# A change to a kernel

A Trainium2 kernel in raw Bass. Each change is traced through the code before it is run; then its result is given, and at the end why.

## The kernel

This version passes the check below. Parts that the changes do not touch are left out, as marked.

~~~python
import concourse.bass as bass
from concourse import mybir
from contextlib import ExitStack
F32 = mybir.dt.float32
F32R = mybir.dt.float32r
I32 = mybir.dt.int32
ALU = mybir.AluOpType
ACT = mybir.ActivationFunctionType
AX = mybir.AxisListType
B, N, D = 64, 256, 192
H, DK = 12, 16
Q = 64
STRIDE = N // Q
G, GC = 2, D // 2
PR = H // 2
PG = PR // G
PC = 2 * DK
MAXREL = 32
T = B * Q
NT = T // 128
TOK = 2 * N
REL = 128
E, TOPK, I = 16, 4, 192
EP = E // 2
M1 = 6 * 128
CH = 512
NC = T // CH
ALPHA, LIMIT, EPS = 1.702, 7.0, 1e-5
SCALE = DK ** -0.5
class At:
    def __init__(self, c, r=None):
        self.c, self.r, self.par = c, r, c % 2
    def __add__(self, d):
        return At(self.c + d, self.r)
    @property
    def n(self):
        return self.c if self.r is None else 2 * self.r + self.c
    @property
    def half(self):
        return self.c // 2 if self.r is None else self.r + self.c // 2
    def on(self, n):
        return self.r is not None or 0 <= self.c < n
def wait(e, sem, value):
    if not isinstance(value, int) or value > 0:
        e.wait_ge(sem, value)
def sweep(e, n, body, lead=1, lag=1):
    rounds = (n - 3 - lead) // 2
    for c in range(-lead, 3):
        body(At(c))
    with e.Fori(0, rounds) as r:
        for p in range(2):
            body(At(3 + p, r))
    for c in range(3 + 2 * rounds, n + lag):
        body(At(c))
class Chain:
    def __init__(self, e, sem, per, k):
        self.e, self.sem, self.base, self.m = e, sem, per * k.n, 0
    def __call__(self, ins):
        self.m += 1
        ins.then_inc(self.sem, 1)
        self.e.wait_ge(self.sem, self.base + self.m)
def tile_of(hall, k):
    return hall[:, bass.ds(k.n * D, D)]
def pool_attention(nc, hall, ident, hmask, qmask, a):
    with ExitStack() as c:
        sb = lambda n, s, d=F32: c.enter_context(nc.sbuf_tensor(n, s, d))
        ps = lambda n, s: c.enter_context(nc.psum_tensor(n, s, F32))
        sem = lambda n: c.enter_context(nc.semaphore(n))
        x = sb("p_x", [GC, 2, G, TOK])
        wqkv = sb("p_wqkv", [GC, G, 3 * D])
        wproj = sb("p_wproj", [GC, G, D])
        bqk = sb("p_bqk", [GC, 2 * G])
        bv = sb("p_bv", [128, D])
        bproj = sb("p_bproj", [128, D])
        qmax = sb("p_qmax", [GC, G, 2, Q])
        qpad = sb("p_qpad", [GC, 2, G, 2, PG * 2 * Q])
        kT = sb("p_kT", [GC, 2, G, TOK])
        v = sb("p_v", [128, 2, 4, D])
        p = sb("p_p", [128, 2, PR, N])
        pT = sb("p_pT", [128, 2, PR * 2, 128])
        negmax = sb("p_negmax", [128, 2, PR])
        total = sb("p_total", [128, 2, PR])
        inv = sb("p_inv", [128, 2, PR])
        idle = sb("p_idle", [128, 2])
        osel = sb("p_osel", [GC, G * 2, Q])
        oT = sb("p_oT", [GC, G, 2 * Q])
        ringA = [ps(f"p_psA{n}", [128, 512]) for n in range(2)]
        scores = [ps(f"p_psS{n}", [128, 2, N]) for n in range(3)]
        ringT = [ps(f"p_psT{n}", [128, 4, 128]) for n in range(2)]
        psO = ps("p_psO", [128, 512])
        s_w = sem("p_weights")
        s_x = [sem(f"p_x_in{n}") for n in range(2)]
        s_qk = sem("p_qk_mm")
        s_v = sem("p_v_mm")
        s_qmax = sem("p_qmax_done")
        s_qpad = sem("p_qpad_done")
        s_kT = sem("p_kT_done")
        s_vsb = sem("p_v_done")
        s_s = sem("p_scores_mm")
        s_mx = sem("p_max_done")
        s_exp = sem("p_exp_done")
        s_inv = sem("p_inv_done")
        s_p = sem("p_probs_done")
        s_t = sem("p_transposed")
        s_ta = sem("p_pT_by_act")
        s_tv = sem("p_pT_by_dve")
        s_pv = sem("p_pv_mm")
        s_osel = sem("p_osel_half")
        s_oT = sem("p_oT_done")
        s_out = sem("p_out_mm")
        s_h = sem("p_h_done")
        with nc.Block() as block:
            @block.sync
            def _(sp):
                for dst, src in ((wqkv[:, :, :], a["wqkvT"]), (wproj[:, :, :], a["wprojT"]),
                                 (bqk[:, :], a["bqk"]), (bv[:, :], a["bv"]), (bproj[:, :], a["bproj"])):
                    sp.dma_start(dst, src).then_inc(s_w, 16)
                def load(k):
                    if not k.on(NT):
                        return
                    wait(sp, s_v, 2 * (k.n - 1))
                    sp.dma_start(x[:, k.par, :, :], a["xT"][:, :, bass.ds(k.n * TOK, TOK)])\
                      .then_inc(s_x[k.par], 16)
                sweep(sp, NT, load, lead=0, lag=0)
            @block.tensor
            def _(pe):
                pe.wait_ge(s_w, 5 * 16)
                def project_qk(k):
                    if not k.on(NT):
                        return
                    pe.wait_ge(s_x[k.par], 16 * (k.half + 1))
                    for n in range(4):
                        which, g = n // G, n % G
                        if n < 2:
                            wait(pe, s_vsb, 2 * (k.n - 1) + n + 1)
                        else:
                            pe.wait_ge(s_qmax, 2 * k.n + g + 1)
                        for h in range(G):
                            last = nc.tensor.matmul(
                                ringA[n % 2][0:GC, :], wqkv[:, h, which * D + g * GC:which * D + (g + 1) * GC],
                                x[:, k.par, h, :], start=h == 0, stop=h == G - 1)
                        last.then_inc(s_qk, 1)
                def project_v(k):
                    if not k.on(NT):
                        return
                    for t in range(4):
                        if t % 2 == 0:
                            pe.wait_ge(s_kT, 2 * k.n + t // 2 + 1)
                        for h in range(G):
                            last = nc.tensor.matmul(
                                ringA[t // 2][:, (t % 2) * D:(t % 2 + 1) * D],
                                x[:, k.par, h, t * 128:(t + 1) * 128], wqkv[:, h, 2 * D:3 * D],
                                start=h == 0, stop=h == G - 1)
                        if t % 2:
                            last.then_inc(s_v, 1)
                def score(k, b):
                    if not k.on(NT):
                        return
                    if b == 0:
                        pe.wait_ge(s_qpad, 4 * k.n + 4)
                        pe.wait_ge(s_kT, 2 * k.n + 2)
                    for j in range(PR):
                        if j % 2 == 0:
                            wait(pe, s_exp, 12 * k.n + 6 * (b - 1) + j + 2)
                        g, i = j // PG, j % PG
                        last = nc.tensor.matmul(
                            scores[j // 2][:, j % 2, :], qpad[:, k.par, g, b, i * 128:(i + 1) * 128],
                            kT[:, k.par, g, b * N:(b + 1) * N], start=True, stop=True)
                        if j % 2:
                            last.then_inc(s_s, 1)
                def weigh(k, b):
                    if not k.on(NT):
                        return
                    for u in range(3):
                        n = 3 * b + u
                        s, per, before = ((s_tv, 2, 0), (s_ta, 4, 0), (s_ta, 4, 1),
                                          (s_tv, 2, 1), (s_ta, 4, 2), (s_ta, 4, 3))[n]
                        wait(pe, s, per * k.n + before)
                        pe.wait_ge(s_p, 6 * k.n + n + 1)
                        for m in range(4):
# ... lines 181 to 184 left out
                    if b == 0:
                        wait(pe, s_h, k.n)
                    for j in range(PR):
                        if j % 2 == 0:
# ... lines 189 to 197 left out
                            last = nc.tensor.matmul(
                                psO[i * PC:(i + 1) * PC, (2 * g + b) * 128:(2 * g + b + 1) * 128],
                                v[:, k.par, 2 * b + kt, j * PC:(j + 1) * PC], pT[:, b, 2 * j + kt, :],
                                start=kt == 0, stop=kt == 1)
                    last.then_inc(s_pv, 1)
                def project_out(k):
                    if not k.on(NT):
                        return
                    pe.wait_ge(s_oT, k.n + 1)
                    for g in range(G):
                        last = nc.tensor.matmul(psO[:, 0:D], oT[:, g, :], wproj[:, g, :],
                                                start=g == 0, stop=g == G - 1)
                    last.then_inc(s_out, 1)
                def body(i):
                    score(i, 0)
                    project_qk(i + 1)
                    weigh(i + -1, 1)
                    score(i, 1)
                    project_out(i + -1)
                    project_v(i + 1)
                    weigh(i, 0)
                sweep(pe, NT, body)
            @block.scalar
            def _(act):
                act.wait_ge(s_w, 5 * 16)
                def exps(k, b):
                    if not k.on(NT):
                        return
                    for j in range(PR):
                        if j % 2 == 0:
                            act.wait_ge(s_mx, 6 * k.n + 3 * b + j // 2 + 1)
                        nc.scalar.activation(p[:, b, j, :], scores[j // 2][:, j % 2, :], ACT.Exp,
                                             bias=negmax[:, b, j:j + 1], scale=1.0,
                                             accum_out=total[:, b, j:j + 1]).then_inc(s_exp, 1)
                def copy_k(k):
                    if not k.on(NT):
                        return
                    for g in range(G):
                        act.wait_ge(s_qk, 4 * k.n + 2 + g + 1)
                        nc.scalar.activation(kT[:, k.par, g, :], ringA[g][0:GC, :], ACT.Identity,
                                             bias=bqk[:, G + g:G + g + 1]).then_inc(s_kT, 1)
                def copy_pT(k, b):
                    if not k.on(NT):
                        return
                    for u in (0, 2):
                        n = 3 * b + u
                        act.wait_ge(s_t, 6 * k.n + n + 1)
                        nc.scalar.activation(pT[:, b, 4 * u:4 * u + 4, :], ringT[n % 2][:, :, :],
                                             ACT.Copy).then_inc(s_ta, 1)
                def body(i):
                    exps(i, 0)
                    copy_k(i + 1)
                    copy_pT(i + -1, 1)
                    exps(i, 1)
                    copy_pT(i, 0)
                sweep(act, NT, body)
            @block.vector
            def _(dve):
                dve.wait_ge(s_w, 5 * 16)
                def pool_q(k):
                    if not k.on(NT):
                        return
                    for g in range(G):
                        dve.wait_ge(s_qk, 4 * k.n + g + 1)
                        nc.vector.tensor_reduce(
                            qmax[:, g, :, :],
                            ringA[g][0:GC, :].rearrange("p (b s w) -> p b w s", b=2, s=STRIDE),
                            AX.X, ALU.max).then_inc(s_qmax, 1)
                    for g in range(G):
                        dve.wait_ge(s_qmax, 2 * k.n + g + 1)
                        for b in range(2):
                            nc.vector.scalar_tensor_tensor(
                                out=qpad[:, k.par, g, b, :].rearrange("p (m w) -> p m w", w=Q),
                                in0=qmax[:, g, b, :].unsqueeze(1).broadcast_to([GC, 2 * PG, Q]),
                                scalar=bqk[:, g:g + 1], in1=qmask[:, :, :],
                                op0=ALU.add, op1=ALU.mult).then_inc(s_qpad, 1)
                def row_max(k, b):
                    if not k.on(NT):
                        return
                    for u in range(3):
                        dve.wait_ge(s_s, 6 * k.n + 3 * b + u + 1)
                        nc.vector.tensor_reduce(negmax[:, b, 2 * u:2 * u + 2], scores[u][:, :, :], AX.X,
                                                ALU.max, negate=True).then_inc(s_mx, 1)
                def invert(k, b):
                    if not k.on(NT):
                        return
                    dve.wait_ge(s_exp, 12 * k.n + 6 * b + 6)
                    nc.vector.reciprocal(inv[:, b, :], total[:, b, :]).then_inc(s_inv, 1)
                def copy_pT(k, b):
                    if not k.on(NT):
                        return
                    n = 3 * b + 1
                    dve.wait_ge(s_t, 6 * k.n + n + 1)
                    nc.vector.tensor_copy(pT[:, b, 4:8, :], ringT[n % 2][:, :, :]).then_inc(s_tv, 1)
                def select_heads(k):
                    if not k.on(NT):
                        return
                    dve.wait_ge(s_pv, 2 * k.n + 2)
                    o = psO[0:GC, :].rearrange("p (m h w) -> p m h w", h=2, w=Q)
                    nc.vector.tensor_scalar(osel[:, :, :], o[:, :, 0, :], hmask[:, 0:1], None, ALU.mult)\
                      .then_inc(s_osel, 1)
                    dve.wait_ge(s_osel, k.n + 1)
                    nc.vector.scalar_tensor_tensor(
                        out=oT[:, :, :].rearrange("p g (b w) -> p (g b) w", w=Q), in0=o[:, :, 1, :],
                        scalar=hmask[:, 1:2], in1=osel[:, :, :], op0=ALU.mult, op1=ALU.add).then_inc(s_oT, 1)
                def copy_out(k):
                    if not k.on(NT):
                        return
                    dve.wait_ge(s_out, k.n + 1)
                    nc.vector.tensor_tensor(tile_of(hall, k), psO[:, 0:D], bproj[:, :], ALU.add)\
                      .then_inc(s_h, 1)
                def copy_v(k):
                    if not k.on(NT):
                        return
                    for t in range(2):
                        dve.wait_ge(s_v, 2 * k.n + t + 1)
                        nc.vector.tensor_tensor(
                            v[:, k.par, 2 * t:2 * t + 2, :],
                            ringA[t][:, 0:2 * D].rearrange("p (m n) -> p m n", n=D),
                            bv[:, :].unsqueeze(1).broadcast_to([128, 2, D]), ALU.add).then_inc(s_vsb, 1)
                def body(i):
                    row_max(i, 0)
                    pool_q(i + 1)
                    invert(i, 0)
                    copy_pT(i + -1, 1)
                    select_heads(i + -1)
                    row_max(i, 1)
                    copy_out(i + -1)
                    copy_v(i + 1)
                    invert(i, 1)
                    copy_pT(i, 0)
                sweep(dve, NT, body)
            @block.gpsimd
            def _(pool):
                def body(k):
                    for b in range(2):
                        pool.wait_ge(s_inv, 2 * k.n + b + 1)
                        nc.gpsimd.tensor_tensor(idle[:, b:b + 1], inv[:, b, 0:1], inv[:, b, 0:1], ALU.mult)
                        for j in range(PR):
                            last = nc.gpsimd.tensor_scalar(p[:, b, j, :], p[:, b, j, :], inv[:, b, j:j + 1],
                                                           1.0, ALU.mult, ALU.mult)
                            if j % 2:
                                last.then_inc(s_p, 1)
                sweep(pool, NT, body, lead=0, lag=0)
def local_attention(nc, hall, tAh, tAl, tBs, wT, ident, hmask, qmask, scratch, a):
    with ExitStack() as c:
        sb = lambda n, s, d=F32: c.enter_context(nc.sbuf_tensor(n, s, d))
        ps = lambda n, s: c.enter_context(nc.psum_tensor(n, s, F32))
        sem = lambda n: c.enter_context(nc.semaphore(n))
        wqkv = sb("l_wqkv", [GC, G, 3 * D])
        wo = sb("l_wo", [GC, G, D])
        bqk = sb("l_bqk", [GC, 2 * G])
        bv = sb("l_bv", [128, D])
        bo = sb("l_bo", [128, D])
        tscale = sb("l_tscale", [128, D])
        gw = sb("l_gw", [128, 2, E])
        gb = sb("l_gb", [128, E])
        lower = sb("l_lower", [128, E, E], I32)
        b2 = sb("l_b2", [2 * E, D])
        mhalf = sb("l_minus_half", [128, 1])
        idle = sb("l_idle", [128, 3])
        stats = sb("l_stats", [128, 6])
        meanvar = sb("l_meanvar", [128, 2, 2])
        vareps = sb("l_vareps", [128, 2])
        rstd = sb("l_rstd", [128, 2])
        xn = sb("l_xn", [128, D])
        xnT = sb("l_xnT", [GC, G, 128])
        qpad = sb("l_qpad", [GC, G, 2, PG * 2 * Q])
# ... lines 366 to 398 left out
        ringA = [ps(f"l_psA{n}", [128, 512]) for n in range(2)]
# ... lines 400 to 403 left out
        s_w = sem("l_weights")
        s_zero = sem("l_gate_zeros")
# ... lines 406 to 458 left out
        loads = ((wqkv[:, :, :], a["awqkv"]), (wo[:, :, :], a["awo"]), (bqk[:, :], a["abqk"]),
                 (bv[:, :], a["abv"]), (bo[:, :], a["abo"]), (tscale[:, :], a["tscale"]),
                 (gw[:, 0, :], a["gwT"][0:128, :]), (gw[0:D - 128, 1, :], a["gwT"][128:D, :]),
                 (gb[:, :], a["gb"]), (lower[:, :, :], a["lower"]), (b2[:, :], a["b2dup"]),
                 (kr[:, 0, 0, Q:], a["relT"]), (kr[:, 0, 1, Q:], a["relT"]),
                 (kr[:, 1, 0, Q:], a["relT"]), (kr[:, 1, 1, Q:], a["relT"]))
        W_ALL = 16 * len(loads)
        with nc.Block() as block:
            @block.sync
            def _(sp):
                sp.wait_ge(s_zero, 1)
                for dst, src in loads:
                    sp.dma_start(dst, src).then_inc(s_w, 16)
                sp.wait_ge(s_w, W_ALL)
                def skew(k):
                    par = k.par
                    sp.wait_ge(s_sqa, 3 * k.n + 2)
                    sp.wait_ge(s_sqv, 3 * k.n + 2)
                    sp.dma_start(scratch[par, 0, :, :, :], sq[:, par, 0, :, Q:]).then_inc(s_wr[par], 16)
                    sp.wait_ge(s_sqa, 3 * k.n + 3)
                    sp.wait_ge(s_sqv, 3 * k.n + 3)
                    sp.dma_start(scratch[par, 1, :, :, :], sq[:, par, 1, :, Q:]).then_inc(s_wr[par], 16)
                    sp.wait_ge(s_wr[par], 32 * (k.half + 1))
                    row = PR * REL
                    for b in range(2):
                        for h in range(2):
                            src = bass.AP(scratch.tensor, ((par * 2 + b) * 128 + h * Q) * row + Q - 1,
                                          [[row - 1, Q], [REL, PR], [1, Q]])
                            sp.dma_start(bias[h * Q:(h + 1) * Q, par, b, :, :], src).then_inc(s_rd[par], 16)
                sweep(sp, NT, skew, lead=0, lag=0)
            @block.tensor
            def _(pe):
                pe.wait_ge(s_w, W_ALL)
                def transpose_xn(k):
                    if not k.on(NT):
                        return
                    pe.wait_ge(s_xn, k.n + 1)
                    wait(pe, s_kr, 2 * k.n)
                    for g in range(G):
                        last = nc.tensor.transpose(ringA[0][0:GC, g * 128:(g + 1) * 128],
                                                   xn[:, g * GC:(g + 1) * GC], ident[:, :])
                    last.then_inc(s_xT, 1)
                def project_qkv(k):
                    if not k.on(NT):
                        return
                    pe.wait_ge(s_xnT, k.n + 1)
                    wait(pe, s_vsb, k.n)
                    for which in range(2):
                        for g in range(G):
                            for h in range(G):
                                last = nc.tensor.matmul(
                                    ringA[1 - which][0:GC, g * 128:(g + 1) * 128],
                                    wqkv[:, h, which * D + g * GC:which * D + (g + 1) * GC], xnT[:, h, :],
                                    start=h == 0, stop=h == G - 1)
                        last.then_inc((s_q, s_k)[which], 1)
                    pe.wait_ge(s_qpad, 4 * k.n + 4)
                    for h in range(G):
# ... lines 516 to 518 left out
                def score(k):
                    if not k.on(NT):
                        return
                    pe.wait_ge(s_qpad, 4 * k.n + 4)
                    pe.wait_ge(s_kr, 2 * k.n + 2)
                    for u in range(6):
                        b = u // 3
                        wait(pe, (s_sqa, s_sqv)[u % 2], 3 * k.n + u // 2)
                        for m in range(2):
                            j = 2 * (u % 3) + m
                            g, i = j // PG, j % PG
                            last = nc.tensor.matmul(ringS[u % 2][:, m, :], qpad[:, g, b, i * 128:(i + 1) * 128],
                                                    kr[:, g, b, :], start=True, stop=True)
                        last.then_inc(s_s, 1)
                def weigh(k):
                    if not k.on(NT):
                        return
                    wait(pe, s_oT, 2 * k.n)
                    pe.wait_ge(s_p, k.n + 1)
                    for r, js in ((0, range(0, 4)), (1, range(4, 6))):
                        wait(pe, (s_pTb, s_pTa)[r], k.n + r)
                        for j in js:
                            last = nc.tensor.transpose(psT[:, j % 4, :],
                                                       p2[:, j, :, :].rearrange("p b w -> p (b w)"), ident[:, :])
                        last.then_inc(s_t, 1)
                    for j in range(PR):
                        if j == 4:
                            pe.wait_ge(s_w, W_ALL)
                            pe.wait_ge(s_pTb, k.n + 1)
                        g, i = j // PG, j % PG
# ... lines 549 to 553 left out
                def project_out(k):
                    if not k.on(NT):
                        return
                    wait(pe, s_b2, k.n)
                    pe.wait_ge(s_oT, 2 * k.n + 2)
                    for g in range(G):
# ... lines 560 to 583 left out
                def expert_bias(k):
                    if not k.on(NT):
                        return
                    pe.wait_ge(s_wT, k.n + 1)
                    nc.tensor.matmul(psH[:, 0:D], w32T[:, :], b2[:, :], start=True, stop=True).then_inc(s_b2m, 1)
                def body(i):
                    transpose_xn(i + 1)
                    score(i)
                    transpose_t(i + -2)
                    gates(i + -2)
                    weigh(i + -1)
                    project_qkv(i + 1)
                    transpose_w(i + -2)
                    expert_bias(i + -2)
                    project_out(i + -1)
                sweep(pe, NT, body, lead=1, lag=2)
            @block.scalar
            def _(act):
                act.wait_ge(s_w, W_ALL)
                def copy_xnT(k):
                    if not k.on(NT):
                        return
                    act.wait_ge(s_xT, k.n + 1)
                    nc.scalar.activation(xnT[:, :, :], ringA[0][0:GC, 0:G * 128], ACT.Copy).then_inc(s_xnT, 1)
                def copy_k(k):
                    if not k.on(NT):
                        return
                    act.wait_ge(s_k, k.n + 1)
                    for g in range(G):
                        nc.scalar.activation(
                            kr[:, g, :, 0:Q],
                            ringA[0][0:GC, g * 128:(g + 1) * 128].rearrange("p (b w) -> p b w", b=2),
                            ACT.Identity, bias=bqk[:, G + g:G + g + 1]).then_inc(s_kr, 1)
                def copy_scores(k):
                    if not k.on(NT):
                        return
                    wait(act, s_wr[k.par], 32 * k.half)
                    for u in (0, 2, 4):
                        act.wait_ge(s_s, 6 * k.n + u + 1)
                        j = 2 * (u % 3)
                        nc.scalar.activation(sq[:, k.par, u // 3, j:j + 2, :], ringS[0][:, :, :], ACT.Copy)\
                          .then_inc(s_sqa, 1)
                def exps(k):
                    if not k.on(NT):
                        return
                    act.wait_ge(s_sub, k.n + 1)
                    nc.scalar.activation(z[:, :, :, :], z[:, :, :, :], ACT.Exp).then_inc(s_exp, 1)
                def copy_pT(k):
                    if not k.on(NT):
                        return
                    for r, (lo, hi) in enumerate(((0, 4), (4, 6))):
                        act.wait_ge(s_t, 2 * k.n + r + 1)
                        nc.scalar.activation(pT[:, lo:hi, :], psT[:, 0:hi - lo, :], ACT.Copy)\
                          .then_inc((s_pTa, s_pTb)[r], 1)
                def squares(k):
                    if not k.on(NT):
                        return
                    act.wait_ge(s_hn, k.n + 1)
                    nc.scalar.activation(square[:, :], hn[:, :], ACT.Square, accum_out=ss[:, :]).then_inc(s_ss, 1)
                def copy_tT(k):
                    if not k.on(NT):
                        return
                    act.wait_ge(s_tTm, k.n + 1)
                    nc.scalar.activation(tT[:, :, :], psH[:, 0:256], ACT.Copy).then_inc(s_tT, 1)
                def gate_exp(k):
# ... lines 649 to 652 left out
                def body(i):
                    copy_xnT(i + 1)
                    exps(i + -1)
                    copy_scores(i)
                    copy_tT(i + -2)
                    gate_exp(i + -2)
                    copy_pT(i + -1)
                    copy_k(i + 1)
                    squares(i + -1)
# ... lines 662 to 695 left out
                def copy_v(k):
                    if not k.on(NT):
                        return
                    dve.wait_ge(s_v, k.n + 1)
                    nc.vector.tensor_tensor(v[:, k.par, :], ringA[1][:, 0:D], bv[:, :], ALU.add)\
                      .then_inc(s_vsb, 1)
# ... lines 702 to 726 left out
                def select_heads(k):
                    if not k.on(NT):
                        return
                    dve.wait_ge(s_pv, k.n + 1)
                    for b in range(2):
                        nc.vector.tensor_scalar(osel[:, b, :, :], psO[b][0:GC, :, 0:Q], hmask[:, 0:1], None,
                                                ALU.mult).then_inc(s_os, 1)
                    for b in range(2):
                        dve.wait_ge(s_os, 2 * k.n + b + 1)
                        nc.vector.scalar_tensor_tensor(
                            out=oT[:, :, b * Q:(b + 1) * Q], in0=psO[b][0:GC, :, Q:2 * Q], scalar=hmask[:, 1:2],
                            in1=osel[:, b, :, :], op0=ALU.mult, op1=ALU.add).then_inc(s_oT, 1)
# ... lines 739 to 823 left out
                def body(i):
                    less_max(i + -1)
                    copy_scores(i)
                    split_t(i + -2)
                    row_sum(i + -1)
                    route(i + -2)
                    split_w(i + -2)
                    norm1_stats(i + 2)
                    norm1(i + 2)
                    pad_q(i + 1)
                    select_heads(i + -1)
                    copy_v(i + 1)
                    copy_wT(i + -2)
                    add_bias(i + -2)
                    norm2(i + -1)
# ... lines 839 to 842 left out
            def _(pool):
                nc.gpsimd.memset(gw[:, 1, :], 0.0).then_inc(s_zero, 1)
                def add_bias(k):
                    if not k.on(NT):
                        return
                    pool.wait_ge(s_rd[k.par], 64 * (k.half + 1))
                    wait(pool, s_p, k.n)
                    nc.gpsimd.tensor_tensor(z[:, :, :, :].rearrange("p j b w -> p b j w"),
                                            sq[:, k.par, :, :, 0:Q], bias[:, k.par, :, :, :], ALU.add)\
                      .then_inc(s_z, 1)
                def normalise(k):
                    if not k.on(NT):
                        return
                    pool.wait_ge(s_inv, k.n + 1)
                    wait(pool, s_t, 2 * k.n)
                    nc.gpsimd.tensor_tensor(p2[:, :, :, :].rearrange("p j b w -> p (j b) w"),
                                            z[:, :, :, :].rearrange("p j b w -> p (j b) w"),
                                            inv[:, :].unsqueeze(2).broadcast_to([128, 2 * PR, Q]),
                                            ALU.mult).then_inc(s_p, 1)
                def power(k, need, src, dst, done):
                    if not k.on(NT):
                        return
                    pool.wait_ge(need, k.n + 1)
                    nc.gpsimd.tensor_tensor(dst, src, mhalf[:, :], ALU.pow).then_inc(done, 1)
                def body(i):
                    add_bias(i + -1)
                    normalise(i + -1)
                    power(i + 2, s_ve, vareps[:, 0:1], rstd[:, 0:1], s_rstd)
                    power(i + -1, s_ve2, vareps[:, 1:2], rstd[:, 1:2], s_rstd2)
                    power(i + -1, s_ms, mseps[:, :], rrms[:, :], s_rr)
                pool.wait_ge(s_half, 1)
                sweep(pool, NT, body, lead=2, lag=1)
def experts(nc, hall, tAh, tAl, tBs, wT, out, a):
    STEPS = EP * NC
    with ExitStack() as c:
        sb = lambda n, s, d=F32: c.enter_context(nc.sbuf_tensor(n, s, d))
        ps = lambda n, s: c.enter_context(nc.psum_tensor(n, s, F32))
        sem = lambda n: c.enter_context(nc.semaphore(n))
# ... lines 881 to 937 left out
        with nc.Block() as block:
            @block.sync
            def _(sp):
                sp.dma_start(b1[:, :, :], a["b1"]).then_inc(s_b1, 16)
                def load_stage(n):
                    sp.dma_start(stage[:, :, :], a["w1"][:, bass.ds(n * 2 * M1, 2 * M1)]).then_inc(s_st, 16)
                    sp.dma_start(selst[:, :, :], a["sel"][:, bass.ds(n * 3 * 128, 3 * 128)]).then_inc(s_st, 16)
                def load_w2(n, par):
                    sp.dma_start(w2[:, par, :, :], a["w2"][:, bass.ds(n * 3 * D, 3 * D)]).then_inc(s_w2[par], 16)
                load_stage(0)
                load_w2(0, 0)
                for n in range(1, EP):
                    sp.wait_ge(s_hi, 3 * n)
                    sp.wait_ge(s_lo, 2 * n)
                    load_stage(n)
                    if n > 1:
                        sp.wait_ge(s_y, 2 * NC * (n - 1))
                    load_w2(n, n % 2)
                for ch in range(NC):
                    sp.wait_ge(s_acc, 2 * (NC * (EP - 1) + ch + 1))
                    sp.dma_start(out[:, ch * 4:(ch + 1) * 4, :],
                                 hall[:, ch * 4 * D:(ch + 1) * 4 * D].rearrange("p (t n) -> p t n", n=D))\
                      .then_inc(s_out, 16)
                sp.wait_ge(s_out, 16 * NC)
            @block.tensor
            def _(pe):
                def second(s, par, wpar, subs):
                    for sub in subs:
                        if sub == 0:
                            pe.wait_ge(s_a, 3 * s)
                        if sub % 2 == 0:
                            wait(pe, s_acc, 2 * (s - 2) + sub // 2 + 1)
                        for m in range(3):
                            last = nc.tensor.matmul(psY[sub // 2][:, sub % 2, :],
                                                    y[:, par, m, sub * 128:(sub + 1) * 128], w2[:, wpar, m, :],
                                                    start=m == 0, stop=m == 2)
                        if sub % 2:
                            last.then_inc(s_y, 1)
                def each(ep):
                    pe.wait_ge(s_lo, 2 * ep.n + 2)
                    pe.wait_ge(s_hi, 3 * ep.n + 3)
                    def step(ep, ch, par, s):
                        cols = bass.ds(ch * CH, CH)
                        for m in range(3):
                            n = 3 * s + m
                            ring = (par + m) % 2
                            for dst, half, need, done in ((psG, 0, s_gs, s_g), (psL, 1, s_ls, s_l)):
                                wait(pe, need, n - 1)
                                w = slice((2 * m + half) * 128, (2 * m + half + 1) * 128)
                                parts = ((w1h[:, ep.par, 0, w], tAh), (w1h[:, ep.par, 0, w], tAl),
                                         (w1l[:, ep.par, 0, w], tAh), (w1h[:, ep.par, 1, w], tBs),
                                         (w1l[:, ep.par, 1, w], tBs))
                                for q, (lhsT, rhs) in enumerate(parts):
                                    last = nc.tensor.matmul(dst[ring][:, :], lhsT, rhs[:, cols],
                                                            start=q == 0, stop=q == len(parts) - 1)
                                last.then_inc(done, 1)
                            wait(pe, s_v, n - 1)
                            nc.tensor.matmul(psW[ring][:, :], sel[:, ep.par, m, :], wT[:, cols],
                                             start=True, stop=True).then_inc(s_wb, 1)
                            if isinstance(s, int) and s == 0:
                                continue
                            wpar = 1 - ep.par if isinstance(ch, int) and ch == 0 else ep.par
                            if m == 0 and isinstance(ch, int) and ch == 1:
                                pe.wait_ge(s_w2[ep.par], 16 * (ep.half + 1))
                            second(s, 1 - par, wpar, ((0,), (1,), (2, 3))[m])
                    chunks(pe, ep, step)
                pairs(pe, each)
                second(STEPS, 1, 1, range(4))
            @block.scalar
            def _(act):
                def round_weights(n, par):
                    act.wait_ge(s_st, 32 * (n + 1))
                    for m in range(2):
                        nc.scalar.activation(w1h[:, par, m, :], stage[:, m, :], ACT.Copy).then_inc(s_hi, 1)
                    nc.scalar.activation(sel[:, par, :, :], selst[:, :, :], ACT.Copy).then_inc(s_hi, 1)
                def each(ep):
                    def step(ep, ch, par, s):
                        for m in range(3):
                            n, ring = 3 * s + m, (par + m) % 2
                            act.wait_ge(s_gs, n + 1)
                            wait(act, s_a, n - 1)
                            nc.scalar.activation(sig[:, ring, :], glu[:, ring, :], ACT.Sigmoid, scale=ALPHA)\
                               .then_inc(s_sg, 1)
                    chunks(act, ep, step, lambda: next_pair(ep, round_weights))
                round_weights(0, 0)
                pairs(act, each)
            @block.vector
            def _(dve):
                dve.wait_ge(s_b1, 16)
                def each(ep):
                    nc.vector.tensor_copy(b1g[:, ep.par, :], b1[:, bass.ds(ep.n, 1), :]).then_inc(s_bp, 1)
                    dve.wait_ge(s_bp, 2 * ep.n + 1)
                    bl = b1g[:, ep.par, :].rearrange("p (m h) -> p m h", h=2)
                    nc.vector.tensor_scalar(bl[:, :, 1], bl[:, :, 1], 1.0, None, ALU.add).then_inc(s_bp, 1)
                    dve.wait_ge(s_bp, 2 * ep.n + 2)
                    def step(ep, ch, par, s):
                        for m in range(3):
                            n, ring = 3 * s + m, (par + m) % 2
                            dve.wait_ge(s_g, n + 1)
                            nc.vector.tensor_scalar(glu[:, ring, :], psG[ring][:, :], b1g[:, ep.par, 2 * m:2 * m + 1],
                                                    LIMIT, ALU.add, ALU.min).then_inc(s_gs, 1)
                            dve.wait_ge(s_l, n + 1)
                            wait(dve, s_a, n - 1)
                            nc.vector.tensor_scalar(lin[:, ring, :], psL[ring][:, :],
                                                    b1g[:, ep.par, 2 * m + 1:2 * m + 2], 1.0 - LIMIT,
                                                    ALU.add, ALU.max).then_inc(s_ls, 1)
                            dve.wait_ge(s_ls, n + 1)
                            nc.vector.scalar_tensor_tensor(out=lin[:, ring, :], in0=lin[:, ring, :],
                                                           scalar=1.0 + LIMIT, in1=glu[:, ring, :],
                                                           op0=ALU.min, op1=ALU.mult).then_inc(s_u, 1)
                            dve.wait_ge(s_sg, n + 1)
                            dve.wait_ge(s_wb, n + 1)
                            nc.vector.tensor_tensor(sig[:, ring, :], psW[ring][:, :], sig[:, ring, :], ALU.mult)\
                              .then_inc(s_v, 1)
                            if m == 2 and not (isinstance(s, int) and s == 0):
                                prev = ch - 1 if not (isinstance(ch, int) and ch == 0) else NC - 1
                                add(prev, s)
                    chunks(dve, ep, step)
                def add(ch, s):
                    for b in range(2):
                        dve.wait_ge(s_y, 2 * (s - 1) + b + 1)
                        part = hall[:, bass.ds((ch * 4 + 2 * b) * D, 2 * D)]
                        nc.vector.tensor_tensor(part, psY[b][:, :, :].rearrange("p t n -> p (t n)"), part,
                                                ALU.add).then_inc(s_acc, 1)
                pairs(dve, each)
                add(NC - 1, STEPS)
            @block.gpsimd
            def _(pool):
                def rest_of_weights(n, par):
                    pool.wait_ge(s_hi, 3 * n + 2)
                    for m in range(2):
                        nc.gpsimd.tensor_tensor(w1l[:, par, m, :], stage[:, m, :], w1h[:, par, m, :].bitcast(F32),
                                                ALU.subtract).then_inc(s_lo, 1)
                def each(ep):
                    def step(ep, ch, par, s):
                        for m in range(3):
                            n, ring = 3 * s + m, (par + m) % 2
                            pool.wait_ge(s_u, n + 1)
                            pool.wait_ge(s_v, n + 1)
                            nc.gpsimd.tensor_tensor(y[:, par, m, :], lin[:, ring, :], sig[:, ring, :], ALU.mult)\
                              .then_inc(s_a, 1)
                    chunks(pool, ep, step, lambda: next_pair(ep, rest_of_weights))
                rest_of_weights(0, 0)
                pairs(pool, each)
def audio_tower(nc, a, out):
    with ExitStack() as c:
        sb = lambda n, s, d=F32: c.enter_context(nc.sbuf_tensor(n, s, d))
# ... lines 1085 to 1092 left out
        scratch = nc.dram_tensor("rel_scratch", (2, 2, 128, PR, REL), F32, kind="Internal").ap()
        s_c = c.enter_context(nc.semaphore("constants_in"))
        s_z = c.enter_context(nc.semaphore("wT_zero"))
        with nc.Block() as block:
            @block.sync
            def _(sp):
                for dst, src in ((ident[:, :], a["ident"]), (hmask[:, :], a["hmask"]), (qmask[:, :, :], a["qmask"])):
                    sp.dma_start(dst, src).then_inc(s_c, 16)
                sp.wait_ge(s_c, 48)
            @block.gpsimd
            def _(pool):
                nc.gpsimd.memset(wT[:, :].bitcast(F32), 0.0).then_inc(s_z, 1)
                pool.wait_ge(s_z, 1)
        pool_attention(nc, hall, ident, hmask, qmask, a)
        local_attention(nc, hall, tAh, tAl, tBs, wT, ident, hmask, qmask, scratch, a)
        experts(nc, hall, tAh, tAl, tBs, wT, out, a)
def kernel(**inputs):
# ... lines 1110 to 1113 left out
    x = {n: np.asarray(v) for n, v in inputs.items()}
    def grouped(w):
        return np.ascontiguousarray(w.reshape(G, GC, -1).transpose(1, 0, 2))
    def rows(b):
        return np.ascontiguousarray(np.broadcast_to(b, (128, b.size)))
    def per_group(*bs):
        return np.ascontiguousarray(np.concatenate([b.reshape(G, GC).T for b in bs], axis=1))
# ... lines 1121 to 1126 left out
    rel = np.clip(Q - 1 - np.arange(REL), -MAXREL, MAXREL) + MAXREL
    relT = np.tile(x["L0_attn_rel_emb"][rel].T, (GC // DK, 1))
    w1, b1 = x["L0_ffn_w1"].reshape(EP, 2, D, 2 * I), x["L0_ffn_b1"].reshape(EP, 2, 1, 2 * I)
    def tiles(w):
        parts = []
        for e in range(2):
            parts += [w[:, e, :, 0:128], w[:, e, :, I:I + 128]]
        for o in (0, I):
            parts += [w[:, 0, :, o + 128:o + I], w[:, 1, :, o + 128:o + I]]
        return np.concatenate(parts, axis=2)
    w1t = tiles(w1)
    w1k = np.stack([w1t[:, 0:128], np.concatenate([w1t[:, 128:D], w1t[:, 128:D]], axis=1)], axis=2)
    b1t = tiles(b1).reshape(EP, 6, 128)
    w2 = x["L0_ffn_w2"].reshape(EP, 2, I, D)
    w2k = np.stack([w2[:, 0, 0:128], w2[:, 1, 0:128], np.concatenate([w2[:, 0, 128:I], w2[:, 1, 128:I]], axis=1)],
                   axis=2)
    sel = np.zeros((128, EP, 3, 128), f)
    for p in range(EP):
        for half in (0, E):
            sel[half + 2 * p, p, 0, :] = 1.0
            sel[half + 2 * p + 1, p, 1, :] = 1.0
            sel[half + 2 * p, p, 2, 0:64] = 1.0
            sel[half + 2 * p + 1, p, 2, 64:128] = 1.0
    arrays = {
        "xT": np.ascontiguousarray(x["x"].reshape(B * N, G, GC).transpose(2, 1, 0)),
        "wqkvT": grouped(x["L0_tok_w_qkv"].T), "wprojT": grouped(x["L0_tok_w_proj"].T),
        "bqk": per_group(bqkv[0:D], bqkv[D:2 * D]), "bv": rows(bqkv[2 * D:]), "bproj": rows(x["L0_tok_b_proj"]),
        "ident": np.eye(128, dtype=f), "hmask": hmask, "qmask": qmask,
        "awqkv": grouped(np.concatenate([x["L0_attn_Wq"], x["L0_attn_Wk"], x["L0_attn_Wv"]], axis=1)),
        "awo": grouped(x["L0_attn_Wo"]), "abqk": per_group(x["L0_attn_bq"], x["L0_attn_bk"]),
        "abv": rows(x["L0_attn_bv"]), "abo": rows(x["L0_attn_bo"]), "tscale": rows(x["L0_ffn_scale"]),
        "gwT": np.ascontiguousarray(x["L0_ffn_gate_w"].T), "gb": rows(x["L0_ffn_gate_b"]),
        "lower": np.ascontiguousarray(np.broadcast_to(lower, (128, E, E))),
        "b2dup": np.concatenate([x["L0_ffn_b2"], x["L0_ffn_b2"]]), "relT": np.ascontiguousarray(relT),
        "w1": np.ascontiguousarray(w1k.transpose(1, 0, 2, 3).reshape(128, -1)),
        "b1": np.ascontiguousarray(b1t.transpose(2, 0, 1)),
        "w2": np.ascontiguousarray(w2k.transpose(1, 0, 2, 3).reshape(128, -1)),
        "sel": sel.reshape(128, -1),
    }
    nc = bacc.Bacc("TRN2", target_bir_lowering=False, num_devices=1)
    feeds, aps = {}, {}
    for name, array in arrays.items():
        feeds["in_" + name] = array
        aps[name] = nc.dram_tensor("in_" + name, array.shape, mybir.dt.from_np(array.dtype), kind="ExternalInput").ap()
    out = nc.dram_tensor("out", (B, Q, D), F32, kind="ExternalOutput").ap()
    audio_tower(nc, aps, out.rearrange("b q n -> (b q) n").rearrange("(t p) n -> p t n", p=128))
    r = run(nc, [feeds], core_ids=[0])
    return r.results[0]["out"]
~~~

## The check

Each version is built for the chip and then run in the instruction-level simulator with its race detector on. The run must end, and the outputs must be finite and agree with the reference within bounds. A version can fail by a data race, a semaphore race, a deadlock, NaN or inf, wrong values, a read of memory that it has not written, or a refusal by the build. The simulator fills memory that was never written with NaN and refuses most reads of bytes that still belong to an earlier tile.

## Change 1, to the kernel above

~~~diff
--- before.py
+++ after.py
@@ -66,8 +66,14 @@
         sb = lambda n, s, d=F32: c.enter_context(nc.sbuf_tensor(n, s, d))
         ps = lambda n, s: c.enter_context(nc.psum_tensor(n, s, F32))
         sem = lambda n: c.enter_context(nc.semaphore(n))
-        x = sb("p_x", [GC, 2, G, TOK])
-        wqkv = sb("p_wqkv", [GC, G, 3 * D])
+        x = sb("p_x", [128, 2, 2, TOK])
+        xah = sb("p_xA_high", [128, 2, TOK], F32R)
+        xal = sb("p_xA_low", [128, 2, TOK], F32R)
+        xbs = sb("p_xB_high_low", [128, 2, TOK], F32R)
+        wqk = sb("p_wqk", [128, 2, 2 * D])
+        wqkh = sb("p_wqk_high", [128, 2, 2 * D], F32R)
+        wqkl = sb("p_wqk_low", [128, 2, 2 * D], F32R)
+        wv = sb("p_wv", [128, 2, D])
         wproj = sb("p_wproj", [GC, G, D])
         bqk = sb("p_bqk", [GC, 2 * G])
         bv = sb("p_bv", [128, D])
@@ -89,6 +95,12 @@
         ringT = [ps(f"p_psT{n}", [128, 4, 128]) for n in range(2)]
         psO = ps("p_psO", [128, 512])
         s_w = sem("p_weights")
+        s_zero = sem("p_wv_zeros")
+        s_wh = sem("p_wqk_high_done")
+        s_wl = sem("p_wqk_low_done")
+        s_xh = sem("p_x_high_done")
+        s_xal = sem("p_xA_low_done")
+        s_xbl = sem("p_xB_low_done")
         s_x = [sem(f"p_x_in{n}") for n in range(2)]
         s_qk = sem("p_qk_mm")
         s_v = sem("p_v_mm")
@@ -109,36 +121,51 @@
         s_oT = sem("p_oT_done")
         s_out = sem("p_out_mm")
         s_h = sem("p_h_done")
+        loads = ((wqk[:, 0, :], a["wqkvT"][0:128, 0:2 * D]), (wqk[0:64, 1, :], a["wqkvT"][128:D, 0:2 * D]),
+                 (wqk[64:128, 1, :], a["wqkvT"][128:D, 0:2 * D]), (wv[:, 0, :], a["wqkvT"][0:128, 2 * D:]),
+                 (wv[0:64, 1, :], a["wqkvT"][128:D, 2 * D:]), (wproj[:, :, :], a["wprojT"]),
+                 (bqk[:, :], a["bqk"]), (bv[:, :], a["bv"]), (bproj[:, :], a["bproj"]))
+        W_ALL = 16 * len(loads)
         with nc.Block() as block:
             @block.sync
             def _(sp):
-                for dst, src in ((wqkv[:, :, :], a["wqkvT"]), (wproj[:, :, :], a["wprojT"]),
-                                 (bqk[:, :], a["bqk"]), (bv[:, :], a["bv"]), (bproj[:, :], a["bproj"])):
+                sp.wait_ge(s_zero, 1)
+                for dst, src in loads:
                     sp.dma_start(dst, src).then_inc(s_w, 16)
                 def load(k):
                     if not k.on(NT):
                         return
                     wait(sp, s_v, 2 * (k.n - 1))
-                    sp.dma_start(x[:, k.par, :, :], a["xT"][:, :, bass.ds(k.n * TOK, TOK)])\
-                      .then_inc(s_x[k.par], 16)
+                    wait(sp, s_xal, k.n - 1)
+                    wait(sp, s_xbl, k.n - 1)
+                    cols = bass.ds(k.n * TOK, TOK)
+                    for dst, src in ((x[:, k.par, 0, :], a["xT"][0:128, cols]),
+                                     (x[0:64, k.par, 1, :], a["xT"][128:D, cols]),
+                                     (x[64:128, k.par, 1, :], a["xT"][128:D, cols])):
+                        sp.dma_start(dst, src).then_inc(s_x[k.par], 16)
                 sweep(sp, NT, load, lead=0, lag=0)
             @block.tensor
             def _(pe):
-                pe.wait_ge(s_w, 5 * 16)
+                pe.wait_ge(s_w, W_ALL)
+                pe.wait_ge(s_wl, 1)
                 def project_qk(k):
                     if not k.on(NT):
                         return
-                    pe.wait_ge(s_x[k.par], 16 * (k.half + 1))
+                    pe.wait_ge(s_xh, 2 * k.n + 2)
+                    pe.wait_ge(s_xal, k.n + 1)
+                    pe.wait_ge(s_xbl, k.n + 1)
                     for n in range(4):
                         which, g = n // G, n % G
                         if n < 2:
                             wait(pe, s_vsb, 2 * (k.n - 1) + n + 1)
                         else:
                             pe.wait_ge(s_qmax, 2 * k.n + g + 1)
-                        for h in range(G):
-                            last = nc.tensor.matmul(
-                                ringA[n % 2][0:GC, :], wqkv[:, h, which * D + g * GC:which * D + (g + 1) * GC],
-                                x[:, k.par, h, :], start=h == 0, stop=h == G - 1)
+                        w = slice(which * D + g * GC, which * D + (g + 1) * GC)
+                        parts = ((wqkh[:, 0, w], xah), (wqkh[:, 0, w], xal), (wqkl[:, 0, w], xah),
+                                 (wqkh[:, 1, w], xbs), (wqkl[:, 1, w], xbs))
+                        for q, (lhsT, rhs) in enumerate(parts):
+                            last = nc.tensor.matmul(ringA[n % 2][0:GC, :], lhsT, rhs[:, k.par, :],
+                                                    start=q == 0, stop=q == len(parts) - 1)
                         last.then_inc(s_qk, 1)
                 def project_v(k):
                     if not k.on(NT):
@@ -146,11 +173,11 @@
                     for t in range(4):
                         if t % 2 == 0:
                             pe.wait_ge(s_kT, 2 * k.n + t // 2 + 1)
-                        for h in range(G):
+                        for h in range(2):
                             last = nc.tensor.matmul(
                                 ringA[t // 2][:, (t % 2) * D:(t % 2 + 1) * D],
-                                x[:, k.par, h, t * 128:(t + 1) * 128], wqkv[:, h, 2 * D:3 * D],
-                                start=h == 0, stop=h == G - 1)
+                                x[:, k.par, h, t * 128:(t + 1) * 128], wv[:, h, :],
+                                start=h == 0, stop=h == 1)
                         if t % 2:
                             last.then_inc(s_v, 1)
                 def score(k, b):
@@ -219,7 +246,14 @@
                 sweep(pe, NT, body)
             @block.scalar
             def _(act):
-                act.wait_ge(s_w, 5 * 16)
+                act.wait_ge(s_w, W_ALL)
+                nc.scalar.activation(wqkh[:, :, :], wqk[:, :, :], ACT.Copy).then_inc(s_wh, 1)
+                def round_x(k):
+                    if not k.on(NT):
+                        return
+                    act.wait_ge(s_x[k.par], 48 * (k.half + 1))
+                    nc.scalar.activation(xah[:, k.par, :], x[:, k.par, 0, :], ACT.Copy).then_inc(s_xh, 1)
+                    nc.scalar.activation(xbs[:, k.par, :], x[:, k.par, 1, :], ACT.Copy).then_inc(s_xh, 1)
                 def exps(k, b):
                     if not k.on(NT):
                         return
@@ -248,12 +282,20 @@
                     exps(i, 0)
                     copy_k(i + 1)
                     copy_pT(i + -1, 1)
+                    round_x(i + 2)
                     exps(i, 1)
                     copy_pT(i, 0)
-                sweep(act, NT, body)
+                sweep(act, NT, body, lead=2)
             @block.vector
             def _(dve):
-                dve.wait_ge(s_w, 5 * 16)
+                dve.wait_ge(s_w, W_ALL)
+                def rest_of_x(k):
+                    if not k.on(NT):
+                        return
+                    dve.wait_ge(s_xh, 2 * k.n + 2)
+                    low = xbs[64:128, k.par, :]
+                    nc.vector.tensor_tensor(low, x[64:128, k.par, 1, :], low.bitcast(F32), ALU.subtract)\
+                      .then_inc(s_xbl, 1)
                 def pool_q(k):
                     if not k.on(NT):
                         return
@@ -322,14 +364,27 @@
                     copy_pT(i + -1, 1)
                     select_heads(i + -1)
                     row_max(i, 1)
+                    rest_of_x(i + 2)
                     copy_out(i + -1)
                     copy_v(i + 1)
                     invert(i, 1)
                     copy_pT(i, 0)
-                sweep(dve, NT, body)
+                sweep(dve, NT, body, lead=2)
             @block.gpsimd
             def _(pool):
-                def body(k):
+                nc.gpsimd.memset(wv[:, 1, :], 0.0).then_inc(s_zero, 1)
+                pool.wait_ge(s_wh, 1)
+                nc.gpsimd.tensor_tensor(wqkl[:, :, :], wqk[:, :, :], wqkh[:, :, :].bitcast(F32), ALU.subtract)\
+                  .then_inc(s_wl, 1)
+                def rest_of_x(k):
+                    if not k.on(NT):
+                        return
+                    pool.wait_ge(s_xh, 2 * k.n + 2)
+                    nc.gpsimd.tensor_tensor(xal[:, k.par, :], x[:, k.par, 0, :], xah[:, k.par, :].bitcast(F32),
+                                            ALU.subtract).then_inc(s_xal, 1)
+                def normalise(k):
+                    if not k.on(NT):
+                        return
                     for b in range(2):
                         pool.wait_ge(s_inv, 2 * k.n + b + 1)
                         nc.gpsimd.tensor_tensor(idle[:, b:b + 1], inv[:, b, 0:1], inv[:, b, 0:1], ALU.mult)
@@ -338,7 +393,10 @@
                                                            1.0, ALU.mult, ALU.mult)
                             if j % 2:
                                 last.then_inc(s_p, 1)
-                sweep(pool, NT, body, lead=0, lag=0)
+                def body(i):
+                    normalise(i)
+                    rest_of_x(i + 2)
+                sweep(pool, NT, body, lead=2, lag=0)
 def local_attention(nc, hall, tAh, tAl, tBs, wT, ident, hmask, qmask, scratch, a):
     with ExitStack() as c:
         sb = lambda n, s, d=F32: c.enter_context(nc.sbuf_tensor(n, s, d))
@@ -1148,8 +1206,8 @@
             sel[half + 2 * p, p, 2, 0:64] = 1.0
             sel[half + 2 * p + 1, p, 2, 64:128] = 1.0
     arrays = {
-        "xT": np.ascontiguousarray(x["x"].reshape(B * N, G, GC).transpose(2, 1, 0)),
-        "wqkvT": grouped(x["L0_tok_w_qkv"].T), "wprojT": grouped(x["L0_tok_w_proj"].T),
+        "xT": np.ascontiguousarray(x["x"].reshape(B * N, D).T),
+        "wqkvT": np.ascontiguousarray(x["L0_tok_w_qkv"].T), "wprojT": grouped(x["L0_tok_w_proj"].T),
         "bqk": per_group(bqkv[0:D], bqkv[D:2 * D]), "bv": rows(bqkv[2 * D:]), "bproj": rows(x["L0_tok_b_proj"]),
         "ident": np.eye(128, dtype=f), "hmask": hmask, "qmask": qmask,
         "awqkv": grouped(np.concatenate([x["L0_attn_Wq"], x["L0_attn_Wk"], x["L0_attn_Wv"]], axis=1)),
~~~

### Trace

1. The diff in order, T = 4096 and NT = 32.
- SBUF: `x` goes from `[GC,2,G,TOK]` to `[128,2,2,TOK]`. `xah`, `xal`, `xbs` (F32R, two slots each), `wqk`, `wqkh`, `wqkl` and `wv` replace `wqkv`.
- Six semaphores are new: `s_zero`, `s_wh`, `s_wl`, `s_xh`, `s_xal`, `s_xbl`.
- SP: nine loads behind `s_zero`; `load` has two more waits and three DMAs on `s_x[par]`.
- PE: start waits, `project_qk` (five products into `ringA[n % 2][0:GC]`), `project_v` (`wv`, two halves).
- ACT: `wqkh`, `round_x(i + 2)`, `lead=2`.
- DVE: `rest_of_x(i + 2)` on `xbs[64:128]`, `lead=2`.
- Pool: memset of `wv[:, 1, :]`, `wqkl`, `rest_of_x(i + 2)`, `lead=2`.
- Host: `xT` is now [192, 16384] and `wqkvT` [192, 576], ungrouped.

2. Space. Added per partition: three x parts at 2*512*4 = 4096 bytes each, 12288; three qk weights at 2*384*4 = 3072, 9216; `wv` 1536. `wqkv` took 4608, so growth is 18432. The printed tensors of this stage now sum to about 88.7 thousand bytes. Outside them stand `hall` (32*192*4 = 24576), `tAh`, `tAl`, `tBs` and `wT` (4096 columns by use, 16384 each) and small masks: about 92 thousand. `audio_tower`'s allocation lines are left out, but the sum of about 181 thousand lies well under the roughly 208 KiB the Trainium skill gives as usable, so space is not near the limit. PSUM is unchanged.

3. Weight start-up. Is there a cycle? Pool issues `memset(wv[:, 1, :]).then_inc(s_zero, 1)` with no earlier wait. SP passes `sp.wait_ge(s_zero, 1)`, then nine DMAs bring `s_w` to 144 = `W_ALL`. ACT waits for 144, writes `wqkh`, raises `s_wh`; Pool subtracts and raises `s_wl`; PE waits for both `s_w` and `s_wl`. It is a straight chain. `wqk` is read by Pool only after `s_wh`, hence after `s_w`.

4. Unwritten bytes. `wqk` has slot 0 from rows 0..127 and slot 1 from rows 128..191 in both partition halves. `wv[:, 1, :]` is zeroed, then 0..63 loaded, and the zero is ordered before the load by `s_zero`. `x[:, par, 1, :]` has both halves loaded. Zeros in `wv[64:128, 1]` therefore multiply finite duplicates, so V counts rows 128..191 once.

5. Arithmetic of q and k. `xah`/`xal` hold rounded and remaining parts of rows 0..127. `xbs` holds rounded rows 128..191 in partitions 0..63 and, after `rest_of_x`, the remainder in 64..127. `wqkh[:, 1]` duplicates the weight, so that product gives Wh*xh + Wh*xl, and `wqkl[:, 1]` gives Wl*xh + Wl*xl. For the first 128 rows Wh*xh, Wh*xl and Wl*xh are summed; only Wl*xl is dropped, a second-order term. Columns `which * D + g * GC` reach 384 at most, matching `wqk`'s width. Host row order d is now used plainly for both x and W, so contraction indices agree. The same five-part product is already printed in `experts`.

6. Legality. `low` and `x[64:128, k.par, 1, :]` both start at partition 64, so the DVE's two SBUF inputs share a quadrant and the hang condition of the Trainium skill's VectorE page does not arise. Input 1 and output are the same element addresses, elementwise, 4 bytes each. The producers of the F32R tiles write them as F32R; reads by DVE and Pool go through `bitcast(F32)`, as `w1h` does in `experts`. Pool touches SBUF only. Output 96 x 512 fp32 fits one bank, with K = 128 from partition 0. The narrower 96-column stationary is new for F32R here; the Trainium skill reports that float32r forces col_grp, while clearing still follows the written quadrants, and 96 is exactly three quadrants. Each group starts with `q == 0` and adds four, so accumulation is intact.

7. Sweep bounds. With lead=2 rounds = (32 - 5)//2 = 13: static -2..2, loop n = 3..28, then 29 up to 32 (ACT, DVE) or 31 (Pool). In the loop `i + 2` reaches at most 30, so the unconditional `on` is safe. Static 30 gives k = 32, off. PE keeps lead=1: static -1..2, loop 3..30, then 31, 32. In a loop trip At(5, r) has n = 2r+5, par 1, half r+2, which equals n//2. Counts agree: every k from 0 to 31 is rounded once on ACT, DVE and Pool.

8. Loads and `s_x`. Can a later load's increments meet an earlier wait? load(k) needs `s_v` >= 2(k-1), that is project_v(k-2) done, and `s_xal`, `s_xbl` >= k-1, that is both rest_of_x(k-2). Each of those waited for `s_xh` 2(k-2)+2, raised after ACT passed 48*(half+1) for k-2. So at load(2), counts for `s_x[0]` start at 48 with the wait for 48 already past. Three DMAs per trip give 96 for k = 2. The readers of the old bytes (ACT, DVE, Pool, PE project_v) are all behind the three waits.

9. Overwrite of the split buffers. ACT's round_x(2) in body 0 writes slot 0, read by project_qk(0). Just before, `copy_k(i + 1)` waits for `s_qk` 4*1+4 = 8, so project_qk(1) and earlier are complete; in a middle trip i = 10, round_x(12) follows `s_qk` 48, past project_qk(10). PE had itself waited for `s_xal` and `s_xbl` of that k, so DVE's in-place work and Pool's reads of the old tile are also behind. Pool's `xal` and DVE's `xbs` low writes wait for `s_xh` 2k+2, which carries that order. On the read side PE waits for `s_xh`, `s_xal`, `s_xbl`; the removed `s_x` wait on PE, also needed by `project_v`, is covered because ACT's increment follows its `s_x` wait.

10. Deadlock, first trips. Body -2: ACT round_x(0), DVE and Pool rest_of_x(0); load(0) and load(1) have no positive waits. PE body -1 project_qk(0) needs `s_xh` 2, `s_xal` 1, `s_xbl` 1: given. Groups 2 and 3 need `s_qmax`, from DVE pool_q(0), which precedes DVE's rest_of_x(1). ACT copy_k(0) then round_x(1); DVE rest_of_x(1) waits for `s_xh` 4, then copy_v(0). project_v(0) needs only `s_kT`. Body 0: load(2) needs `s_v` 2, met; round_x(2) precedes exps(0,1), and DVE's row_max(0,1) precedes its rest_of_x(2), which waits on round_x(2) already reachable after copy_k(1).

11. Does Pool hold PE up in a circle? Pool does normalise(0) before rest_of_x(2), and needs `s_inv` 2, from DVE invert(0,1) after rest_of_x(2) and copy_v(1). Those need ACT exps(0,1) and PE project_v(1), all in body 0. PE needs `s_xal` 3 only at project_qk(2) in body 1; weigh(0,0) before it needs `s_p` 1..3, from normalise(0)'s b = 0, which needs `s_inv` 1 only. No edge runs back. At the end, project_qk(31) in PE body 30 needs `s_xal` 32 from Pool body 29, which precedes normalise(30), so the tail drains.

12. Remaining lines. Part of `weigh` is left out, but the diff does not touch it; its semaphores `s_p`, `s_t`, `s_ta`, `s_tv` keep their counts. PSUM order of `ringA` retains the `s_vsb`, `s_qmax` and `s_kT` waits, so no reader meets the longer five-product group. Rounding differences feed a top-4 choice later, but the split leaves an error of about fp32 size.

13. Weighing. No fault was found. The riskiest new access is round_x(i + 2) overwriting `xah`/`xbs` while PE may read them; `act.wait_ge(s_qk, 4 * k.n + 2 + g + 1)` in copy_k(i + 1) closes it. The residue is a build rule for 96-column F32R operands or a numerical flip in routing. The forecast is a pass.

Verdict before the run: it passes the check (chance of passing: 88 in 100).

### Result

The version passed the check.

## Why change 1 passed

A near version failed with a data race:

~~~text
RaceCondition: Serialization hazard (Pool instruction with Q7 core 4 reading SBUF partitions 64-79 then Pool instruction with Q7 core 0 reading SBUF partitions 64-79): the earlier instruction is Pool instruction #9 and engine Pool is only synchronized with Pool instructions through #6 when the current instruction issues; two Q7 cores both reading, or both writing, the same 16 SBUF partitions at the same time can corrupt data and hang the Pool engine (seen on trn2 hardware). Make the Pool engine wait for the earlier instruction's completion before it issues the current one.
Earlier instruction:
[cut]
~~~

From that version to this one (the hunks that bear on the fault; 3 others are left out):

~~~diff
--- before.py
+++ after.py
@@ -287,4 +290,11 @@
             def _(dve):
                 dve.wait_ge(s_w, W_ALL)
+                def rest_of_x(k):
+                    if not k.on(NT):
+                        return
+                    dve.wait_ge(s_xh, 2 * k.n + 2)
+                    low = xbs[64:128, k.par, :]
+                    nc.vector.tensor_tensor(low, x[64:128, k.par, 1, :], low.bitcast(F32), ALU.subtract)\
+                      .then_inc(s_xbl, 1)
                 def pool_q(k):
                     if not k.on(NT):
@@ -355,9 +365,10 @@
                     select_heads(i + -1)
                     row_max(i, 1)
+                    rest_of_x(i + 2)
                     copy_out(i + -1)
                     copy_v(i + 1)
                     invert(i, 1)
                     copy_pT(i, 0)
-                sweep(dve, NT, body)
+                sweep(dve, NT, body, lead=2)
             @block.gpsimd
             def _(pool):
@@ -371,8 +382,5 @@
                     pool.wait_ge(s_xh, 2 * k.n + 2)
                     nc.gpsimd.tensor_tensor(xal[:, k.par, :], x[:, k.par, 0, :], xah[:, k.par, :].bitcast(F32),
-                                            ALU.subtract).then_inc(s_xl, 1)
-                    low = xbs[64:128, k.par, :]
-                    nc.gpsimd.tensor_tensor(low, x[64:128, k.par, 1, :], low.bitcast(F32), ALU.subtract)\
-                      .then_inc(s_xl, 1)
+                                            ALU.subtract).then_inc(s_xal, 1)
                 def normalise(k):
                     if not k.on(NT):
~~~

The weakest place is Pool. The Trainium skill's GPSIMD page says consecutive Pool instructions are no barrier between Q7 cores. The message adds that two cores both reading, or both writing, the same 16 partitions at once can corrupt data and hang Pool on trn2.

Cores count from the operand's start partition. In the near version Pool issued the `xal` subtract over 128 partitions from 0, so core 4 reads 64-79. Next came the subtract on `x[64:128, k.par, 1, :]` and `low = xbs[64:128, k.par, :]`, whose core 0 reads 64-79. Both waited only for `s_xh`; nothing made Pool wait for the first. Of the printed Pool instructions in this stage, only that second subtract has core 0 on 64-79. The message's #9 is likely the `xal` subtract; the `wqkl` subtract, also over 128 partitions from 0, would show the same core 4, and the message is cut before it names the instruction. Either way, the pair needs the instruction that starts at 64.

In this version that subtract is the DVE's `rest_of_x`, `nc.vector.tensor_tensor(low, ...)`, with its own count `s_xbl`. Pool keeps `xal`, `wqkl`, the `wv` memset and `normalise`, all starting at partition 0 over 128 partitions, so each core keeps its own 16 throughout. The DVE form is safe too: both its SBUF inputs start at 64, the same quadrant. `pe.wait_ge(s_xbl, k.n + 1)` carries the moved result to its readers, and `wait(sp, s_xbl, k.n - 1)` holds back the load that overwrites the `x` it read.

The trace in hindsight. The forecast was right, but the trace did not close the deciding risk. Step 6 says only that Pool "touches SBUF only" and never compares the start partitions of neighbouring Pool instructions; step 13 names the `round_x` overwrite as riskiest, which step 9 does close. Space, sweep bounds, `s_x` counts and `s_qk` 8 and 48 recount correctly. The pass settles, in the simulator, the 96-column F32R operand and the routing doubt of step 12, whose "about fp32 size" was a guess. Step 2 inferred sizes from partly left-out `audio_tower` lines. No run on a chip is shown.

To carry over. When a change adds Pool compute instructions, compare the start partition of each with its unsynchronised Pool neighbours: where their partitions overlap, a differing start can put different Q7 cores on the same 16 partitions, and if both read or both write them, put a wait or an explicit drain between the two instructions or use another engine.
